# A change to a kernel

A Trainium2 kernel in raw Bass. Each change is traced through the code before it is run; then its result is given, and at the end why.

## The inputs

From the reference program:

~~~python
kernel_name = 'mk_seq_preln_d2_jaxref_r8_bd11f4'
~~~

The reference program's inputs, by name, type and shape:

~~~text
L0_attn_x: float32 [4, 256, 256]
L0_attn_Wqkv: float32 [256, 384]
L0_attn_bqkv: float32 [384]
L0_attn_Wout: float32 [256, 256]
L0_attn_bout: float32 [256]
L0_ffn_gate_w: float32 [32, 256]
L0_ffn_Wg: float32 [32, 256, 96]
L0_ffn_Wu: float32 [32, 256, 96]
L0_ffn_Wd: float32 [32, 96, 256]
L0_ffn_cWg: float32 [16, 256, 128]
L0_ffn_cWu: float32 [16, 256, 128]
L0_ffn_cWd: float32 [16, 128, 256]
L1_attn_w_in: float32 [256, 256]
L1_attn_b_in: float32 [256]
L1_attn_fm_in_w: float32 [1024, 256]
L1_attn_fm_conv_w: float32 [512, 4]
L1_attn_fm_conv_b: float32 [512]
L1_attn_fm_xproj_w: float32 [160, 512]
L1_attn_fm_dt_w: float32 [512, 128]
L1_attn_fm_dt_b: float32 [512]
L1_attn_fm_A_log: float32 [512, 16]
L1_attn_fm_D: float32 [512]
L1_attn_fm_out_w: float32 [256, 512]
L1_attn_bm_in_w: float32 [1024, 256]
L1_attn_bm_conv_w: float32 [512, 4]
L1_attn_bm_conv_b: float32 [512]
L1_attn_bm_xproj_w: float32 [160, 512]
L1_attn_bm_dt_w: float32 [512, 128]
L1_attn_bm_dt_b: float32 [512]
L1_attn_bm_A_log: float32 [512, 16]
L1_attn_bm_D: float32 [512]
L1_attn_bm_out_w: float32 [256, 512]
L1_attn_ln_g: float32 [256]
L1_attn_ln_b: float32 [256]
L1_attn_w_out: float32 [256, 256]
L1_attn_b_out: float32 [256]
L1_ffn_lut: float32 [16]
L1_ffn_gate_idx: int32 [688, 256]
L1_ffn_up_idx: int32 [688, 256]
L1_ffn_down_idx: int32 [256, 688]
~~~

## The kernel

This version passes the check below. Parts that the changes do not touch are left out, as marked.

~~~python
from contextlib import ExitStack
import numpy as np
import concourse.bass as bass
from concourse import mybir
ALU = mybir.AluOpType
ACT = mybir.ActivationFunctionType
AX = mybir.AxisListType
F32 = mybir.dt.float32
F32R = mybir.dt.float32r
U32 = mybir.dt.uint32
I32 = mybir.dt.int32
BF16 = mybir.dt.bfloat16
P = 128
D = 256
KC = D // P
NSEQ, SEQ = 4, 256
T = NSEQ * SEQ
NB = T // P
HALF = 512
NH = T // HALF
# ... lines 21 to 26 left out
NEXP, TOPK, INTER = 32, 4, 96
NCH, CINTER = 16, 128
SMALL = 0.05
NPAIR = NEXP // 2
OVER = T * TOPK // P - 1
TILES = NEXP + OVER
BOTH = 2 * (INTER + CINTER)
SHIFT = 2 * INTER
PW = SHIFT + BOTH
PAIR_W = KC * PW + 3 * D
OVER_W = KC * BOTH + 2 * D
PSLOTS, OSLOTS = 12, 16
XROW = D + 2 * NEXP
# ... lines 40 to 45 stand in the diff
PADC = DCONV - 1
SEGC = SEQ + 2 * PADC
SEGS = SEQ + 1
FI = 688
FB = [(m * P, min(P, FI - m * P)) for m in range((FI + P - 1) // P)]
LUT = 16
FM, UP = FB[-1][0], P // 2
BW = UP + FB[-1][1]
LUTW = KC * (2 * FM + BW) + len(FB) * D
LCH = 865
assert LUTK * LCH >= LUTW
START = 5
class Core:
# ... lines 59 to 63 left out
    def counters(self, prefix, names, by):
        found = [self.sem(prefix + n) for n in names.split()]
# ... lines 66 to 79 left out
    def over(self, name, shape, under, dt=F32, skip=0):
        assert skip + np.prod(shape[1:]) * 4 <= self.size[under.name] and self.size[under.name] % 32 == 0
        return self.nc.alloc_sbuf_tensor_at(name, shape, dt, offset=self.at[under.name] + skip)
    def sb_twice(self, ctx, name, shape, over, over_shape):
# ... lines 84 to 86 left out
        return under, self.nc.alloc_sbuf_tensor_at(over, over_shape, F32R, offset=self.nc.sbuf_base - size)
# ... lines 88 to 91 left out
def keep_awake(e, g, bank, times):
    for _ in range(times):
        e.matmul(bank.rearrange("p (a q) -> p a q", q=P), g.ident[:, :],
                 g.ident[:, :].unsqueeze(1).broadcast_to([P, HALF // P, P]), start=True, stop=True)
def constants(c, g):
    nc = c.nc
    s_set, s_const = c.sem("s_set"), c.sem("s_const")
    with nc.Block() as block:
        @block.gpsimd
        def _(e):
            e.memset(g.ident[:, :], 0.0).then_inc(s_set, 1)
# ... lines 103 to 106 left out
            e.affine_select(out=g.ident[:, :], in_=g.ident[:, :], compare_op=ALU.not_equal, fill=1.0,
                            base=0, pattern=[[-1, P]], channel_multiplier=1).then_inc(s_const, 1)
            e.wait_ge(s_const, 3)
def layernorm(c, g, name, src, feat, loads=None, beside=None, xn=None, table=None):
    nc = c.nc
    sem = lambda n: c.sem(f"{name}_{n}")
    s_stat, s_aggr, s_var, s_sd, s_r, s_xn, s_tp, s_ev = map(sem, "stat aggr var sd r xn tp ev".split())
    with ExitStack() as ctx:
        stats = c.sb(ctx, name + "_stats", [P, NB, 6])
        mv = c.sb(ctx, name + "_mv", [P, NB, 2])
        sm = c.sb(ctx, name + "_sm", [P, 5, NB])
        xn = c.sb(ctx, name + "_xn", [P, NB, D]) if xn is None else xn
        ps = c.ps(ctx, name + "_ps", [P, KC, T])
        var, sd, r, q = (sm[:, i, :] for i in range(4))
        with nc.Block() as block:
# ... lines 122 to 126 left out
            def _(e):
# ... lines 128 to 131 left out
                for n in range(NB):
                    e.wait_ge(s_stat, n + 1)
                    e.bn_aggr(mv[:, n, :], stats[:, n, :]).then_inc(s_aggr, 1)
                e.wait_ge(s_aggr, NB)
                e.tensor_scalar(var, mv[:, :, 1], EPS, None, ALU.add).then_inc(s_var, 1)
                e.wait_ge(s_sd, 1)
                e.reciprocal(r, sd).then_inc(s_r, 1)
                e.wait_ge(s_r, 1)
                e.tensor_tensor(q, r, r, ALU.mult).then_inc(s_r, 1)
                e.wait_ge(s_r, 2)
                e.tensor_tensor(q, q, var, ALU.mult).then_inc(s_r, 1)
                e.wait_ge(s_r, 3)
                e.tensor_scalar(q, q, -0.5, 1.5, ALU.mult, ALU.add).then_inc(s_r, 1)
                e.wait_ge(s_r, 4)
                e.tensor_tensor(r, r, q, ALU.mult).then_inc(s_r, 1)
                e.wait_ge(s_r, 5)
                for n in range(NB):
                    e.tensor_scalar(xn[:, n, :], src[:, n, :], mv[:, n, 0:1], r[:, n:n + 1],
                                    ALU.subtract, ALU.mult).then_inc(s_xn, 1)
                e.wait_ge(s_tp, NB * KC)
                e.tensor_copy(feat[:, 1, :], ps[:, 1, :]).then_inc(s_ev, 1)
            @block.scalar
            def _(e):
                e.wait_ge(s_var, 1)
                e.activation(sd, var, ACT.Sqrt).then_inc(s_sd, 1)
                if table:
                    e.preload_act_table_set(table)
                e.wait_ge(s_tp, NB)
                e.activation(feat[:, 0, :], ps[:, 0, :], ACT.Copy).then_inc(s_ev, 1)
            @block.tensor
            def _(e):
                for k in range(KC):
                    for n in range(NB):
                        e.wait_ge(s_xn, n + 1)
                        e.transpose(ps[:, k, n * P:(n + 1) * P], xn[:, n, k * P:(k + 1) * P],
                                    g.ident[:, :]).then_inc(s_tp, 1)
def attention(c, g, wt, beside):
    nc = c.nc
    sem = c.sem
    s_k, s_q, s_v, s_kh, s_kl, s_qh, s_ql, s_z, s_se, s_ma, s_pk, s_ea, s_ed, s_xb = map(
        sem, [f"at_{n}" for n in "k q v kh kl qh ql z se ma pk ea ed xb".split()])
# ... lines 173 to 176 left out
    s_ex, s_oe, s_pa = c.counters("at_", "ex oe pa", nc.scalar)
# ... lines 178 to 180 left out
    with ExitStack() as ctx:
        qs = c.sb(ctx, "qs", [P, PAIRS, HJ, T], F32R)
        kk = c.sb(ctx, "kk", [P, PAIRS, 2, T], F32R)
        v = c.sb(ctx, "v", [P, NB, KV])
        qh, ql = (c.sb(ctx, n, [P, KC, T], F32R) for n in ("qh", "ql"))
        kh, kl = (c.sb(ctx, n, [KV, T], F32R) for n in ("kh", "kl"))
        vT = c.sb(ctx, "vT", [P, T])
        selq = c.sb(ctx, "selq", [P, 2, KC * PAIRS, P], F32R)
        selk = c.sb(ctx, "selk", [KV, 2, PAIRS, P], F32R)
        only = c.sb(ctx, "only", [P, 2])
# ... lines 191 to 205 left out
        FIRST = len(pieces) // NH
# ... lines 207 to 211 left out
        bank = [t % 4 if t < FIRST + 8 else 1 for t in range(len(pieces))]
# ... lines 213 to 235 left out
        with nc.Block() as block:
# ... lines 237 to 240 left out
            def _(e):
# ... lines 242 to 256 left out
                e.tensor_tensor(g.x[:, :, :], g.x[:, :, :],
                                wt.bout[:, :].unsqueeze(1).broadcast_to([P, NB, D]), ALU.add).then_inc(s_xb, 1)
# ... lines 259 to 282 left out
                def step(b, i):
# ... lines 284 to 291 left out
            def _(e):
# ... lines 293 to 329 left out
                def scores(n, u, s):
# ... lines 331 to 333 left out
                    e.wait_ge(s_ex, START + n - 1)
# ... lines 335 to 371 left out
                def step(b, i):
# ... lines 373 to 388 left out
                all_steps(e, step)
            @block.vector
            def _(e):
                def unpack(t):
                    what, at = pieces[t][0], BANKS[bank[t]]
# ... lines 394 to 408 left out
                e.scalar_tensor_tensor(kl[:, :], kps, wt.bkv[0:KV, 0:1], kh[:, :].bitcast(F32), ALU.add,
                                       ALU.subtract).then_inc(s_kl, 1)
                for i in range(KC):
                    e.wait_ge(s_qh, i + 1)
                    e.scalar_tensor_tensor(ql[:, i, :], qps[i], wt.bq[:, i:i + 1], qh[:, i, :].bitcast(F32), ALU.add,
                                           ALU.subtract).then_inc(s_ql, 1)
# ... lines 415 to 420 left out
                def inverse(n, u, s):
                    e.wait_ge(s_ex, START + n + 1)
                    e.reciprocal(ri[:, u, :], rs[:, u, :]).then_inc(s_ri, 1)
                def copy_out(n, u, s):
                    e.wait_ge(s_pt, START + n + 1)
                    e.wait_ge(s_pv, START + n - 1)
                    kbs = slice(0, QB - u % 2)
                    e.tensor_copy(pT[:, u % 2, kbs, :, :], tps[:, kbs, :, :]).then_inc(s_pe, 1)
                def residual(q, qb):
                    e.wait_ge(s_op, START + q + 1)
                    xs = g.x[:, bass.ds(q, 1), :].rearrange("p a d -> p (a d)")
                    e.tensor_tensor(xs, mps[:, 0:D], xs, ALU.add).then_inc(s_x, 1)
                    e.wait_ge(s_x, START + q + 1)
                    e.bn_stats(g.stats[:, bass.ds(q, 1), :].rearrange("p a d -> p (a d)"), xs).then_inc(s_bn, 1)
                def step(b, i):
# ... lines 436 to 445 left out
                all_steps(e, step)
            @block.scalar
            def _(e):
                def unpack(t):
                    what, at = pieces[t][0], BANKS[bank[t]]
# ... lines 451 to 453 left out
                    if what == "k":
                        _, p, h = pieces[t]
                        for a in range(2):
                            i = e.activation(kk[:, p, a, half(h)], at, ACT.Copy, scale=only[:, a:a + 1])
                        i.then_inc(s_ea, 1)
                    elif what == "v":
                        e.activation(v[:, :, :], at.rearrange("p (n w) -> p n w", n=NB), ACT.Copy).then_inc(s_ea, 1)
                    else:
                        _, p, h, j = pieces[t]
                        e.activation(qs[:, p, j, half(h)], at, ACT.Copy).then_inc(s_ea, 1)
# ... lines 464 to 474 left out
                def second_copy(n, u, s):
                    if u % 2:
                        e.wait_ge(s_pt, START + n + 1)
                        e.wait_ge(s_pv, START + n - 1)
                        e.activation(pT[:, u % 2, 1, :, :], tps[:, 1, :, :], ACT.Copy).then_inc(s_pa, 1)
                def exps(n, u, s):
# ... lines 481 to 486 left out
                    a.then_inc(s_ex, 1)
                def heads_out(q, qb):
                    e.wait_ge(s_pv, START + (q + 1) * HJ)
                    e.wait_ge(s_op, START + q - 1)
                    e.activation(oT[:, qb, :, :].rearrange("p k t -> p (k t)"), ops[:, 0:HP * P],
                                 ACT.Copy).then_inc(s_oe, 1)
                def step(b, i):
# ... lines 494 to 497 left out
                    if at := unit(b, i, SCORES):
                        exps(*at)
                    if at := block_end(b, i, VALUES):
                        heads_out(*at)
                all_steps(e, step)
HIGH = 3.0e38
ROWS_SKIP, W_SKIP = 68160, 8192
# ... lines 505 to 513 stand in the diff
    s_xs = sem("xs_out")
    s_wp2 = [sem(f"ex_wp{i}") for i in range(PSLOTS)]
    s_wo2 = [sem(f"ex_wo{i}") for i in range(OSLOTS)]
    XG = 6
    s_xg = [sem(f"ex_xg{i}") for i in range(XG)]
    s_sc = g.scattered
    s_pl = sem("sl_pl")
    s_z, lut_in, s_lf = sem("ex_z"), sem("ex_lut_in"), sem("ex_lf")
    s_tx, s_xc, s_gu, s_si, s_wm, s_ws, s_a, s_ta, s_ac, s_d, s_yc = map(
        sem, [f"ex_{n}" for n in "tx xc gu si wm ws a ta ac d yc".split()])
    s_eqt, s_leq, s_ad = sem("sl_eqt"), sem("lut_eq"), sem("lut_ad")
    wring = c.sb(ctx, "wring", [P, PSLOTS * PAIR_W])
    lt = c.sb(ctx, "lt", [P, 2, LCH + 3])
    eq = c.sb(ctx, "eq", [P, 4, LCH + 3], BF16)
    lut_i = c.over("lut_i", [P, LUTW], wring, I32, skip=4 * (PSLOTS - 8) * PAIR_W)
    lut_n = c.sb(ctx, "lut_n", [P, LUTK * LCH + 3], BF16)
    xnw = c.sb(ctx, "xnw", [P, NB, XROW])
    mv, sm = c.sb(ctx, "ln2_mv", [P, NB, 2]), c.sb(ctx, "ln2_sm", [P, 4, NB])
    var, sd, r, q = (sm[:, i, :] for i in range(4))
    taken = (PSLOTS - 5) * PAIR_W * 4
    def temporary(name, shape, dt=F32):
        nonlocal taken
        made = c.over(name, shape, wring, dt, skip=taken)
        taken += 4 * int(np.prod(shape[1:]))
        return made
    lg, rest = (temporary(n, [P, NB, NEXP + TOPK]) for n in ("lg", "rest"))
# ... lines 540 to 546 stand in the diff
    at_tile = c.sb(ctx, "at_tile", [P, NB, TOPK, TILES + 1])
    tile_of = temporary("tile_of", [P, NB, TOPK, TILES + 1], F32R)
    plane = temporary("plane", [P, TOPK, TILES + 1])
    far, tsum, spare = (temporary(n, [P, TILES + 1]) for n in ("far", "tsum", "spare"))
    apart = c.over("apart", [P, TOPK, P], lt, skip=4 * T)
    cnt = temporary("cnt", [P, NEXP, 7])
    nfl, ovb, dd = (temporary(n, [P, NEXP]) for n in ("nfl", "ovb", "dd"))
    ones, iop = (c.sb(ctx, n, [P, P]) for n in ("ones", "iop"))
    tri2, ones2 = (c.sb(ctx, n, [P, P], BF16) for n in ("tri2", "ones2"))
    mask2 = c.sb(ctx, "mask2", [P, NB, NEXP], BF16)
    iot, ioe, ioo = c.sb(ctx, "iot", [P, TILES + 1]), c.sb(ctx, "ioe", [P, NEXP]), c.sb(ctx, "ioo", [P, OVER])
    ioh = c.sb(ctx, "ioh", [P, 7])
    e1, e2 = c.sb(ctx, "e1c", [P, NEXP]), c.sb(ctx, "e2c", [P, NEXP])
# ... lines 560 to 563 left out
    cmp = c.over("cmp", [P, OVER, NEXP], lt)
    li, ri = (c.sb(ctx, n, [P, TILES + 1], I32) for n in ("li", "yi"))
    iod = c.sb(ctx, "iod", [P, TOPK + TILES + 1])
    gw, mean, off = c.sb(ctx, "gw", [P, KC, D]), c.sb(ctx, "mean", [P, P]), c.sb(ctx, "off", [P, KC, P])
    xg = c.sb(ctx, "xg", [P, XG, XROW])
    xT = c.sb(ctx, "xT", [P, 2, D])
    si = c.sb(ctx, "si", [P, 2, INTER + CINTER])
    wm, ws = c.sb(ctx, "wm", [P, 2, 2, NEXP]), c.sb(ctx, "wsc", [P, 2, 2])
    a = c.over("a", [P, 2, 2, P], g.feat)
# ... lines 573 to 581 stand in the diff
    rows = [P, TOPK, NB // NH, D]
    g.rows_at, g.w_at = c.at[wring.name] + ROWS_SKIP, c.at[wring.name] + W_SKIP
    g.rows0 = c.over("rows_sum0", rows, wring, skip=ROWS_SKIP)
    g.wh = c.over("wh_in", [P, KC, 2 * DI], wring, F32R, skip=W_SKIP)
    g.wl = c.over("wl_in", [P, KC, 2 * DI], wring, F32R, skip=W_SKIP + 8 * KC * DI)
    win = c.over("win_raw", [P, KC, 2 * DI], wring, skip=4 * 4 * PAIR_W)
    def over_at(i):
# ... lines 589 to 617 left out
    def load_rows(e, parts):
        for i in range(TILES - YB, TILES):
            e.wait_ge(s_sc[i % YB], 16 * (i // YB + 1))
        for j in parts:
            e.dma_start(g.rows0[:, j, :, :], dram["ys"][j * ROWS:j * ROWS + HALF, :]
                        .rearrange("(n p) d -> p n d", p=P)).then_inc(g.rows_in[j], 16)
    with nc.Block() as block:
# ... lines 625 to 649 left out
            load_rows(e, range(TOPK // 2))
        @block.scalar
        def _(e):
            e.wait_ge(s_var, 1)
            e.activation(sd, var, ACT.Sqrt).then_inc(s_sd, 1)
            e.preload_act_table_set("exp_and_others")
            for b in range(NB // 2):
# ... lines 657 to 665 stand in the diff
            for k in range(KC):
                e.activation(off[:, k, :], mean[:, :], ACT.Identity, scale=wt.ln[:, 1, k:k + 1]).then_inc(s_of, 1)
            e.wait_ge(s_sh, 1)
# ... lines 669 to 675 stand in the diff
                for n in some:
                    e.wait_ge(s_eqt, n + 1)
                    e.activation(tile_of[:, n, :, :], at_tile[:, n, :, :], ACT.Identity,
                                 scale=tokm[:, n:n + 1]).then_inc(s_bv, 1)
            for i, n in enumerate(range(NB - BY_ACT, NB)):
                if i:
                    by_token(range(NB // 2 - 1))
# ... lines 683 to 690 left out
            for k in range(LUTK):
                w = min((k + 1) * LCH, LUTW)
                e.activation(lut_n[:, k * LCH:w], lut_i[:, k * LCH:w], ACT.Copy).then_inc(s_lf, 1)
            def copy_x(t):
# ... lines 695 to 697 left out
                e.activation(xT[:, t % 2, :], xps[:, t % 2, 0:D], ACT.Copy).then_inc(s_xc, 1)
            def silu(t):
# ... lines 700 to 702 left out
                if second(t):
                    e.activation(si[:, t % 2, INTER:], gups[:, t % 2, 0:CINTER], ACT.Silu)
                    e.activation(si[:, t % 2, 0:INTER], gups[:, t % 2, BOTH - INTER:BOTH], ACT.Silu).then_inc(s_si, 1)
                else:
                    e.activation(si[:, t % 2, :], gups[:, t % 2, INTER:SHIFT + CINTER], ACT.Silu).then_inc(s_si, 1)
            def copy_a(t):
# ... lines 709 to 711 left out
                e.activation(aT[:, t % 2, :, :].rearrange("p k t -> p (k t)"), aps[:, t % 2, 0:2 * P],
                             ACT.Copy).then_inc(s_ac, 1)
            def copy_y(t):
# ... lines 715 to 717 left out
                e.activation(y[:, t % YB, :], yps[:, t % 2, 0:D], ACT.Copy).then_inc(s_yc, 1)
# ... lines 719 to 731 left out
        def _(e):
            for n in range(NB):
                e.bn_aggr(mv[:, n, :], g.stats[:, n, :]).then_inc(s_aggr, 1)
            e.wait_ge(s_aggr, NB)
            e.tensor_scalar(var, mv[:, :, 1], EPS, None, ALU.add).then_inc(s_var, 1)
            e.wait_ge(s_sd, 1)
            e.reciprocal(r, sd).then_inc(s_r, 1)
            e.wait_ge(s_r, 1)
            e.tensor_tensor(q, r, r, ALU.mult).then_inc(s_r, 1)
            e.wait_ge(s_r, 2)
            e.tensor_tensor(q, q, var, ALU.mult).then_inc(s_r, 1)
            e.wait_ge(s_r, 3)
            e.tensor_scalar(q, q, -0.5, 1.5, ALU.mult, ALU.add).then_inc(s_r, 1)
# ... lines 745 to 761 stand in the diff
            for n in range(NB):
                e.match_replace(rest[:, n, :], m8[:, n, :], lg[:, n, :], -HIGH).then_inc(s_mr, 1)
            e.wait_ge(s_mr, NB)
            e.tensor_scalar(mask2[:, :, :], rest[:, :, 0:NEXP], -HIGH, None, ALU.is_equal).then_inc(s_mk, 1)
            e.wait_ge(s_ex, 1)
            e.scalar_tensor_tensor(me[:, :, :], rest[:, :, 0:NEXP], -HIGH, xp[:, :, :], ALU.is_equal,
# ... lines 768 to 787 stand in the diff
            e.tensor_tensor_scan(ovend[:, :], ones[:, 0:NEXP], nfl[:, :], 0.0, ALU.mult, ALU.add).then_inc(s_sl, 1)
            e.wait_ge(s_sl, 3)
            e.tensor_tensor(ovb[:, :], ovend[:, :], nfl[:, :], ALU.subtract).then_inc(s_sl, 1)
            e.wait_ge(s_sl, 4)
            e.scalar_tensor_tensor(dd[:, :], ovb[:, :], float(P), e2[:, :], ALU.mult, ALU.add).then_inc(s_sl, 1)
            e.wait_ge(s_sl, 5)
            e.scalar_tensor_tensor(t1[:, :, :], rps[:, 0:NB, :], float(P), dd[:, :].unsqueeze(1)
                                   .broadcast_to([P, NB, NEXP]), ALU.is_ge, ALU.mult).then_inc(s_sl, 1)
            e.wait_ge(s_sl, 6)
            e.tensor_tensor(t1[:, :, :], rps[:, 0:NB, :], t1[:, :, :], ALU.add).then_inc(s_sl, 1)
            e.wait_ge(s_sl, 7)
            e.tensor_tensor(t2[:, :, :], t1[:, :, :], mask2[:, :, :], ALU.mult).then_inc(s_sl, 1)
            e.wait_ge(s_sl, 8)
            e.wait_ge(s_cc, 1)
            e.tensor_tensor(key[:, :, :], t2[:, :, :], e1m[:, :, :], ALU.add).then_inc(s_sl, 1)
            e.wait_ge(s_sl, 9)
            for n in range(NB):
                e.max(v8[:, n, :], key[:, n, :]).then_inc(s_sl, 1)
            e.wait_ge(s_sl, 17)
            e.tensor_scalar(slot[:, :, :], v8[:, :, 0:TOPK], 1.0, None, ALU.subtract).then_inc(s_sl, 1)
            e.wait_ge(s_sl, 18)
            e.tensor_scalar(slot[:, :, :], slot[:, :, :], P - 1, None, ALU.bitwise_and).then_inc(s_sl, 1)
            e.wait_ge(s_sl, 19)
            e.tensor_copy(lane[:, :, :], slot[:, :, :]).then_inc(s_sl, 1)
            e.wait_ge(s_sl, 20)
            e.scalar_tensor_tensor(tl[:, :, :], v8[:, :, 0:TOPK], 1.0, lane[:, :, :], ALU.subtract,
                                   ALU.subtract).then_inc(s_sl, 1)
            e.tensor_scalar(lneg[:, :, :], lane[:, :, :], -1.0, None, ALU.mult).then_inc(s_va, 1)
            e.wait_ge(s_sl, 21)
            for n in range(NB):
                if n < NB - BY_ACT:
                    e.tensor_tensor(place_of[:, n, :, :], iop[:, :].unsqueeze(1).broadcast_to([P, TOPK, P]),
                                    lane[:, n, :].unsqueeze(2).broadcast_to([P, TOPK, P]), ALU.is_equal).then_inc(s_av, 1)
                wide = [P, TOPK, TILES + 1]
                e.tensor_tensor(at_tile[:, n, :, :], iot[:, :].unsqueeze(1).broadcast_to(wide),
                                tl[:, n, :].unsqueeze(2).broadcast_to(wide), ALU.is_equal).then_inc(s_eqt, 1)
# ... lines 824 to 829 left out
            e.scalar_tensor_tensor(li[:, :], tsum[:, :], float(T), far[:, :], ALU.add, ALU.add).then_inc(s_li, 1)
            e.wait_ge(s_pl, 1)
            e.tensor_tensor(plane[:, :, :], plane[:, :, :], iod[:, 0:TOPK].unsqueeze(2).broadcast_to([P, TOPK, TILES + 1]),
# ... lines 833 to 841 left out
            e.wait_ge(s_wp, 1)
            e.tensor_tensor(wt.w_out[:, :, :], gw[:, :, :], wps[:, 0:1, :].broadcast_to([P, KC, D]),
                            ALU.subtract).then_inc(s_wo, 1)
            e.scalar_tensor_tensor(wt.b_out[:, :], wps[:, 1, :], float(D), wt.b_out[:, :], ALU.mult,
                                   ALU.add).then_inc(s_wo, 1)
            e.tensor_tensor(cmp[:, :, :], ovend[:, :].unsqueeze(1).broadcast_to([P, OVER, NEXP]),
                            ioo[:, :].unsqueeze(2).broadcast_to([P, OVER, NEXP]), ALU.is_le).then_inc(s_ox, 1)
# ... lines 849 to 854 left out
            e.tensor_tensor(own[:, :, :], ioe[:, :].unsqueeze(1).broadcast_to([P, OVER, NEXP]),
                            ovx[:, :].unsqueeze(2).broadcast_to([P, OVER, NEXP]), ALU.is_equal).then_inc(s_eq, 1)
            def chosen(t):
# ... lines 858 to 863 left out
                e.tensor_tensor(wm[:, b, :, :], xg[:, t % XG, D:].rearrange("p (a e) -> p a e", a=2),
                                own[:, i, :].unsqueeze(1).broadcast_to([P, 2, NEXP]), ALU.mult).then_inc(s_wm, 1)
                e.wait_ge(s_wm, i + 1)
                e.tensor_reduce(ws[:, b, :], wm[:, b, :, :], AX.X, ALU.add).then_inc(s_ws, 1)
            def hidden(t):
# ... lines 869 to 881 left out
                e.scalar_tensor_tensor(a[:, b, 0, 0:INTER], gups[:, b, ul:ul + INTER], w1, si[:, b, 0:INTER],
                                       ALU.mult, ALU.mult)
                e.scalar_tensor_tensor(a[:, b, 1, :], gups[:, b, us:us + CINTER], w2, si[:, b, INTER:],
# ... lines 885 to 923 left out
            for i, p in enumerate(WPARTS):
                e.wait_ge(g.s_wh, i + 1)
                e.tensor_tensor(g.wl[:, :, p], win[:, :, p], g.wh[:, :, p].bitcast(F32), ALU.subtract).then_inc(g.s_wl, 1)
        @block.gpsimd
        def _(e):
            small = dict(allow_small_or_imprecise_dtypes=True)
            e.memset(lg[:, :, NEXP:], HIGH).then_inc(s_pad, 1)
            e.memset(mean[:, :], 1.0 / D).then_inc(s_1d, 1)
            e.memset(ones[:, :], 1.0).then_inc(s_k1, 1)
            e.wait_ge(s_k1, 1)
            e.tensor_copy(ones2[:, :], ones[:, :]).then_inc(s_k1, 1)
            e.affine_select(out=iop[:, :], in_=ones[:, :], compare_op=ALU.is_gt, fill=0.0, base=0, pattern=[[1, P]],
                            channel_multiplier=-1).then_inc(s_k1, 1)
            e.wait_ge(s_k1, 3)
            e.tensor_copy(tri2[:, :], iop[:, :]).then_inc(s_k1, 1)
            e.wait_ge(s_k1, 4)
            e.iota(e1[:, :], [[P, NEXP]], base=1, channel_multiplier=0, **small).then_inc(s_k1, 1)
            e.iota(e2[:, :], [[-P, NEXP]], base=(NEXP - 1) * P, channel_multiplier=0, **small).then_inc(s_k1, 1)
            e.iota(ioh[:, :], [[P, 7]], base=P, channel_multiplier=0, **small).then_inc(s_k1, 1)
            e.iota(iop[:, :], [[1, P]], base=0, channel_multiplier=0, **small).then_inc(s_k1, 1)
            e.iota(iot[:, :], [[P, TILES + 1]], base=0, channel_multiplier=0, **small).then_inc(s_k1, 1)
            e.iota(tokm[:, :], [[P, NB]], base=-T, channel_multiplier=1, **small).then_inc(s_k1, 1)
            e.iota(iod[:, :], [[0, (TOPK + TILES + 1) // YB], [ROWS, YB]], base=0, channel_multiplier=0, **small).then_inc(s_k1, 1)
            e.iota(lastrow[:, :], [[1, 1]], base=0, channel_multiplier=1, **small).then_inc(s_k1, 1)
# ... lines 948 to 959 stand in the diff
                    e.wait_ge(s_a, t - XG + 1)
                e.indirect_dma_start(xg[:, t % XG, :], None, dram["xs"],
                                     bass.IndirectOffsetOnAxis(ap=li[:, t:t + 1], axis=0)).then_inc(s_xg[t % XG], 16)
            def scatter(t):
                e.wait_ge(s_yc, t + 1)
                if t == 0:
                    e.wait_ge(s_ri, 1)
# ... lines 967 to 971 left out
                if s + XG < TILES:
                    gather(s + XG)
                if 0 <= s - 3:
                    scatter(s - 3)
            e.memset(wm[:, 0, 0, 0:1], 0.0)
        @block.tensor
        def _(e):
# ... lines 979 to 1009 stand in the diff
            e.matmul(rps[:, 1:, :], ones2[:, :], mask2[:, 0, :].unsqueeze(1).broadcast_to([P, NB, NEXP]), start=True,
                     stop=False, skip_group_check=True)
            e.matmul(rps[:, 1:NB, :], tri2[:, :], mask2[:, 1:, :], start=False, stop=False, skip_group_check=True)
            for n in range(1, NB):
# ... lines 1014 to 1022 stand in the diff
                else:
                    e.wait_ge(s_ap, 2 * TOPK * (n - NB + BY_ACT + 1))
                e.wait_ge(s_bv, n + 1)
                for j in range(TOPK):
                    mm = e.matmul(sps[:, j, :], place_of[:, n, j, :], tile_of[:, n, j, :], start=n + j == 0,
                                  stop=n == NB - 1 and j == TOPK - 1, skip_group_check=True)
            mm.then_inc(s_ls, 1)
            keep_awake(e, g, gups[:, 1, :], 4)
            def turn_x(t):
# ... lines 1032 to 1034 left out
                for k in range(KC):
                    mm = e.transpose(xps[:, t % 2, k * P:(k + 1) * P], xg[:, t % XG, k * P:(k + 1) * P], g.ident[:, :])
                mm.then_inc(s_tx, 1)
            def gate_up(t):
# ... lines 1039 to 1044 left out
                for k in range(KC):
                    mm = e.matmul(gups[:, t % 2, 0:BOTH], xT[:, t % 2, k * P:(k + 1) * P], both[k], start=k == 0,
                                  stop=k == KC - 1)
                mm.then_inc(s_gu, 1)
            def turn_a(t):
# ... lines 1050 to 1052 left out
                for k in range(2):
                    mm = e.transpose(aps[:, t % 2, k * P:(k + 1) * P], a[:, t % 2, k, :], g.ident[:, :])
# ... lines 1055 to 1077 left out
NHS = HALF // SEQ
# ... lines 1079 to 1082 left out
BROWS, CROWS = 3, 5
# ... lines 1084 to 1089 left out
LPARTS = [slice(i * LUTW // 8, (i + 1) * LUTW // 8) for i in range(8)]
WPARTS = [slice(i * D, (i + 1) * D) for i in range(2 * DI // D)]
# ... lines 1092 to 1096 left out
class Side:
    def __init__(self, program):
        self.program, self.due = program, -1
    def advance(self, step):
        while self.due <= step:
# ... lines 1102 to 1136 left out
def dt_weights(e, dram, dr, sc):
    e.dma_start(sc.xp[:, :, :], dram[dr + "_xproj_wT"].rearrange("(k p) n -> p k n", p=P)).then_inc(sc.xp_in, 16)
    e.dma_start(sc.dtw[:, :], dram[dr + "_dt_wT"]).then_inc(sc.xp_in, 16)
def mamba(c, g, dram, wt, ws, acc, hh, hl, xn, sc, first_weights):
    nc = c.nc
    sem = lambda n: c.sem("mb_" + n)
    by_seq = lambda ap: ap.rearrange("p (b s) -> p b s", s=SEQ)
    s_ys = g.rows_in + [sem(f"ys{i}") for i in range(TOPK)]
    s_yx = [sem(f"yx{h}") for h in range(NH)]
    s_st, s_ag, s_va, s_sd, s_in1, s_xn, s_tp, s_ft = map(sem, "st ag va sd in1 xn tp ft".split())
    s_in, s_h, s_hh, s_hl, s_wp = map(sem, "in h hh hl wp".split())
    s_wh, s_wl = g.s_wh, g.s_wl
    s_pad, s_A, s_dg, s_res, s_lh, s_ll = map(sem, "pad A dg res lh ll".split())
    s_x, s_raw, s_c, s_cv, s_z, s_zc, s_xi, s_sz = map(sem, "x raw c cv z zc xi sz".split())
    s_tap, s_cs = sem("tap"), sem("cs")
    s_nt = sem("nt")
    s_xb, s_bcc, s_bc, s_xl, s_lr, s_dm, s_ab, s_e1, s_ln, s_mx, s_dt, s_dtc, s_u = map(
        sem, "xb bcc bc xl lr dm ab e1 ln mx dt dtc u".split())
    s_uf, s_s0 = sem("uf"), sem("s0")
    s_rb, s_rc = ([sem(f"row_{n}{i}") for i in range(w)] for n, w in (("b", BROWS), ("c", CROWS)))
    s_dd, s_yt, s_yb = map(sem, "dd yt yb".split())
    s_da, s_ub, s_sc, s_hv, s_hp, s_av, s_ap, s_sk, s_g, s_om, s_oa = map(
        sem, "da ub sc hv hp av ap sk g om oa".split())
    xi, sz, dt, u, raw, e1 = sc.xi, sc.sz, sc.dt, sc.u, sc.raw, sc.e1
    RB, RC, uB, hS, hV, hP = sc.RB, sc.RC, sc.uB, sc.hS, sc.hV, sc.hP
    with ExitStack() as ctx:
        ya = [c.ps(ctx, f"ya{i}", [P, HALF]) for i in range(2)]
# ... lines 1164 to 1172 left out
        HB = NB // NH
        mv, sm = c.sb(ctx, "ln3_mv", [P, NB, 2]), c.sb(ctx, "ln3_sm", [P, 4, NB])
# ... lines 1175 to 1196 left out
        def conv_tensor(e, k, m):
# ... lines 1198 to 1200 left out
            for t in range(PADC):
# ... lines 1202 to 1204 left out
                mm = e.matmul(S1[:, :], sc.dg[:, m, t, :], raw[:, m % 2, :, o:o + SEQ], start=False, stop=t == PADC - 1,
                              skip_group_check=True)
            mm.then_inc(s_c, 1)
        def project_tensor(e, k):
            e.wait_ge(s_wl, len(WPARTS) * (k // 2 + 1))
            e.wait_ge(s_hl, KC * min(k + 1, NH))
# ... lines 1211 to 1291 left out
        def sum_tensor(e, k, d):
            e.wait_ge(s_mx, DB * k + d + 1)
            e.wait_ge(s_ln, DB * k + d + 1)
            e.matmul(DTB[d][:, :], g.ident[:, :], u[:, d, :], start=False, stop=True,
                     skip_group_check=True).then_inc(s_dt, 1)
# ... lines 1297 to 1311 left out
        def last_out_tensor(e):
# ... lines 1313 to 1316 left out
            for m in range(KC):
                for q in range(2):
                    e.matmul(LB[m][:, :], sc.wo[:, q, m * P:(m + 1) * P], sz[:, k % 2, q, :], start=q == 0, stop=False,
                             skip_group_check=True)
# ... lines 1321 to 1399 left out
        def skip(e, pair, b):
# ... lines 1401 to 1408 left out
            if pair == LASTPAIR:
                mm = e.matmul(ya[b][:, :], sc.dgd[:, d, :], xi[:, seg % 2, d, :], start=True, stop=False,
                              skip_group_check=True)
            else:
                for q in range(HALF // P):
                    at = slice(q * P, (q + 1) * P)
                    mm = e.matmul(ya[b][:, at], xi[:, seg % 2, d, at], sc.dgd[:, d, :], start=q == 0, stop=False,
                                  skip_group_check=True)
# ... lines 1417 to 1703 left out
        with nc.Block() as block:
# ... lines 1705 to 1850 left out
            def _(e):
# ... lines 1852 to 1859 left out
                def gate(pair, b):
# ... lines 1861 to 1885 left out
                def normal(h):
                    var, sd, r, q = (sm[:, i, h * HB:(h + 1) * HB] for i in range(4))
# ... lines 1888 to 2053 left out
def finish(c, g, out, wt, acc, lh, ll):
    nc = c.nc
    sem = lambda n: c.sem("fo_" + n)
    s_t, s_z, s_bs, s_ag, s_va, s_ln, s_r, s_nw, s_x, s_xn, s_tp, s_hi, s_lo = map(
        sem, "t z bs ag va ln r nw x xn tp hi lo".split())
    s_g, s_u, s_si, s_a, s_ah, s_al, s_y, s_xo, s_o = map(sem, "g u si a ah al y xo o".split())
    M, HB = len(FB), NB // NH
# ... lines 2061 to 2064 left out
    with ExitStack() as ctx:
        (gh, uh, bh, dh), (gl, ul, bl, dl) = views(lh), views(ll)
        xh, xl = (c.sb(ctx, n, [P, KC, T], F32R) for n in ("ff_xh", "ff_xl"))
        xn = c.sb(ctx, "ff_xn", [P, NB, D])
        st, mv = c.sb(ctx, "fo_st", [P, 2, NB, 6]), c.sb(ctx, "fo_mv", [P, 2, NB, 2])
# ... lines 2070 to 2287 left out
def build(nc, dram, out):
    with ExitStack() as ctx:
# ... lines 2290 to 2292 left out
        g.feat = c.sb(ctx, "feat", [P, KC, T])
        g.lutw = c.sb(ctx, "lutw", [P, LUTK * LCH])
        g.ident = c.sb(ctx, "ident", [P, P])
# ... lines 2296 to 2298 left out
        dram["xs"] = nc.dram_tensor("x_rows", (ROWS, XROW), F32, kind="Internal").ap()
        dram["ys"] = nc.dram_tensor("y_rows", (TOPK * ROWS, D), F32, kind="Internal").ap()
        dram["bc"] = nc.dram_tensor("bc_rows", (2 * DS, T), F32, kind="Internal").ap()
        wt = Shared()
        chunks = lambda name: dram[name].rearrange("(k p) n -> p k n", p=P)
        wt.gate, wt.w_in, wt.w_out = (c.sb(ctx, n, [P, KC, w]) for n, w in
                                      (("gate", NEXP), ("w_in", D), ("w_out", D)))
        wt.b_in, wt.b_out = c.sb(ctx, "b_in", [P, KC]), c.sb(ctx, "b_out", [P, D])
        wt.ln = c.sb(ctx, "ln_gb", [P, 2, KC])
# ... lines 2308 to 2312 left out
        wt.at_in, wt.late_in, wt.zero_in = c.kept("at_in"), c.kept("late_in"), c.kept("zero_in")
        at = ctx.enter_context(ExitStack())
        wt.wq, wt.wkv = (c.sb(at, n, [P, KC, w]) for n, w in (("wq", D), ("wkv", 2 * KV)))
        wt.wout = c.sb(at, "wout", [P, HJ // 2, D])
        wt.bq, wt.bkv, wt.bout = (c.sb(at, n, [P, w]) for n, w in (("bq", KC), ("bkv", 1), ("bout", D)))
# ... lines 2318 to 2352 left out
        with ExitStack() as mm:
# ... lines 2354 to 2392 left out
            xn = c.over("ln3_xn", [P, NB, D], sc.u)
            mamba(c, g, dram, wt, [wf, wb], acc, hh, hl, xn, sc, first_weights)
        finish(c, g, out, wt, acc, lh, ll)
def kernel(**inputs):
# ... lines 2397 to 2406 left out
    lg, lu, sg, su = (by_feature(f["L0_ffn_" + n]) for n in ("Wg", "Wu", "cWg", "cWu"))
    ld, sd = full_rows(f["L0_ffn_Wd"]), f["L0_ffn_cWd"]
# ... lines 2409 to 2416 left out
    gate, up = f["L1_ffn_gate_idx"], f["L1_ffn_up_idx"]
# ... lines 2418 to 2442 left out
    dram = {k[3:]: nc.dram_tensor(k, v.shape, mybir.dt.from_np(v.dtype), kind="ExternalInput").ap()
# ... lines 2444 to 2448 left out
~~~

## The check

Each version is built for the chip and then run in the instruction-level simulator with its race detector on. The run must end, and the outputs must be finite and agree with the reference within bounds. A version can fail by a data race, a semaphore race, a deadlock, NaN or inf, wrong values, a read of memory that it has not written, or a refusal by the build. The simulator fills memory that was never written with NaN and refuses most reads of bytes that still belong to an earlier tile.

## Change 1, to the kernel above

~~~diff
--- before.py
+++ after.py
@@ -40,6 +40,7 @@
 ROWS = T + P
 YB = 4
 LUTK = 5
+BY_POOL = 6
 BY_ACT = 2
 DI, DS, DCONV, DTR = 512, 16, 4, 128
 DB = DI // P
@@ -505,9 +506,9 @@
 WIN_FREE = 50
 def experts(c, g, dram, wt, ctx):
     nc, sem = c.nc, c.sem
-    s_aggr, s_var, s_sd, s_r, s_xn, s_tp, s_ft = map(sem, [f"ln2_{n}" for n in "aggr var sd r xn tp ft".split()])
-    s_lt, s_lT, s_lg, s_pad, s_le, s_m8, s_mr, s_mk, s_sh, s_ex, s_me, s_sm, s_rc, s_cw, s_rk = map(
-        sem, [f"rt_{n}" for n in "lt lT lg pad le m8 mr mk sh ex me sm rc cw rk".split()])
+    s_aggr, s_var, s_sd, s_r, s_xn, s_xp, s_tp, s_ft = map(sem, [f"ln2_{n}" for n in "aggr var sd r xn xp tp ft".split()])
+    s_lg, s_pad, s_le, s_m8, s_mr, s_mk, s_sh, s_ex, s_me, s_sm, s_rc, s_cw, s_rk = map(
+        sem, [f"rt_{n}" for n in "lg pad le m8 mr mk sh ex me sm rc cw rk".split()])
     s_1d, s_gw, s_of, s_wp, s_wo, s_k1, s_cc = map(sem, [f"rt_{n}" for n in "1d gw of wp wo k1 cc".split()])
     s_sl, s_va = sem("sl_steps"), sem("sl_va")
     s_av, s_ap, s_bv, s_ls, s_ts, s_ri, s_li, s_ox, s_oi, s_eq = map(sem, [f"sl_{n}" for n in "av ap bv ls ts ri li ox oi eq".split()])
@@ -540,7 +541,6 @@
     m8, v8 = temporary("m8", [P, NB, 8]), temporary("v8", [P, NB, 8])
     xp, me, t1, t2, e1m, key = (temporary(n, [P, NB, NEXP]) for n in ("xp", "me", "t1", "t2", "e1m", "key"))
     rsm = temporary("rsm", [P, 2, NB])
-    lT = c.over("lgT", [NEXP, T], lt)
     lane, lneg, tl = (temporary(n, [P, NB, TOPK]) for n in ("lane", "lneg", "tl"))
     slot = temporary("slot", [P, NB, TOPK], I32)
     place_of = temporary("place_of", [P, NB, TOPK, P], F32R)
@@ -573,9 +573,9 @@
     aT = c.over("aT", [P, 2, 2, P], g.feat, skip=4 * 512)
     y = c.over("y", [P, YB, D], g.feat, skip=4 * 1024)
     xps, gups, aps, yps = (c.ps(ctx, n, [P, 2, HALF]) for n in ("xps", "gups", "aps", "yps"))
-    ltps = aps[0:NEXP, :, :]
     lps = xps[:, 0, 0:NB * NEXP].rearrange("p (n e) -> p n e", n=NB)
     rps = xps[:, 1, 0:(NB + 1) * NEXP].rearrange("p (n e) -> p n e", e=NEXP)
+    xs_rows = dram["xs"][0:T, :].rearrange("(n p) d -> p n d", p=P)
     wps = yps[:, 0, :].rearrange("p (a d) -> p a d", a=2)
     sps = yps[:, 1, 0:TOPK * (TILES + 1)].rearrange("p (j t) -> p j t", j=TOPK)
     turned = [gups[:, 0, :], gups[:, 1, :], yps[:, 0, :], yps[:, 1, :]]
@@ -657,9 +657,10 @@
                 e.wait_ge(s_tp, b + 1)
                 e.activation(g.feat[:, :, 2 * b * P:(2 * b + 2) * P], turned[b].rearrange("p (k t) -> p k t", k=KC),
                              ACT.Copy).then_inc(s_ft, 1)
+            e.wait_ge(s_xn, BY_POOL)
+            e.wait_ge(s_xp, NB - BY_POOL)
+            e.dma_start(xs_rows[:, :, 0:D], xnw[:, :, 0:D]).then_inc(s_xs, 16)
             e.wait_ge(wt.late_in, wt.late_n)
-            e.wait_ge(s_lt, 1)
-            e.activation(lT[:, 0:HALF], ltps[:, 0, :], ACT.Copy).then_inc(s_lT, 1)
             for k in range(KC):
                 e.activation(gw[:, k, :], wt.w_out[:, k, :], ACT.Identity, scale=wt.ln[:, 0, k:k + 1]).then_inc(s_gw, 1)
             e.wait_ge(s_1d, 1)
@@ -669,7 +670,7 @@
             e.activation(xp[:, :, :], xp[:, :, :], ACT.Exp).then_inc(s_ex, 1)
             e.preload_act_table_set("silu_and_others")
             e.wait_ge(s_cw, 2)
-            e.dma_start(dram["xs"][0:T, :].rearrange("(n p) d -> p n d", p=P), xnw[:, :, :]).then_inc(s_xs, 16)
+            e.dma_start(xs_rows[:, :, D:], xnw[:, :, D:]).then_inc(s_xs, 16)
             e.wait_ge(s_k1, 14)
             e.wait_ge(s_va, 1)
             def by_token(some):
@@ -745,17 +746,17 @@
             e.wait_ge(s_r, 4)
             e.tensor_tensor(r, r, q, ALU.mult).then_inc(s_r, 1)
             e.wait_ge(s_r, 5)
-            for n in range(NB):
+            for n in range(BY_POOL):
                 e.tensor_scalar(xnw[:, n, 0:D], g.x[:, n, :], mv[:, n, 0:1], r[:, n:n + 1],
                                 ALU.subtract, ALU.mult).then_inc(s_xn, 1)
-            e.wait_ge(s_lt, 2)
-            e.tensor_copy(lT[:, HALF:], ltps[:, 1, :]).then_inc(s_lT, 1)
-            e.wait_ge(s_lg, 1)
             e.wait_ge(s_pad, 1)
-            e.tensor_copy(lg[:, :, 0:NEXP], lps).then_inc(s_le, 1)
-            e.wait_ge(s_le, 1)
-            for n in range(NB):
-                e.max(m8[:, n, :], lg[:, n, :]).then_inc(s_m8, 1)
+            for h in range(NH):
+                some = slice(h * NB // NH, (h + 1) * NB // NH)
+                e.wait_ge(s_lg, h + 1)
+                e.tensor_copy(lg[:, some, 0:NEXP], lps[:, some, :]).then_inc(s_le, 1)
+                e.wait_ge(s_le, h + 1)
+                for n in range(NB)[some]:
+                    e.max(m8[:, n, :], lg[:, n, :]).then_inc(s_m8, 1)
             e.wait_ge(s_m8, NB)
             e.tensor_tensor(xp[:, :, :], lg[:, :, 0:NEXP], m8[:, :, TOPK:TOPK + 1].broadcast_to([P, NB, NEXP]),
                             ALU.subtract).then_inc(s_sh, 1)
@@ -768,20 +769,12 @@
                                    ALU.mult).then_inc(s_me, 1)
             e.wait_ge(s_me, 1)
             e.tensor_reduce(rsm[:, 0, :], me[:, :, :], AX.X, ALU.add).then_inc(s_sm, 1)
-            e.wait_ge(s_sm, 1)
-            e.reciprocal(rsm[:, 1, :], rsm[:, 0, :]).then_inc(s_rc, 1)
-            e.wait_ge(s_rc, 1)
-            e.tensor_tensor(xnw[:, :, D:D + NEXP], me[:, :, :], rsm[:, 1, :].unsqueeze(2)
-                            .broadcast_to([P, NB, NEXP]), ALU.mult).then_inc(s_cw, 1)
-            e.wait_ge(s_cw, 1)
-            e.tensor_scalar(xnw[:, :, D + NEXP:], xnw[:, :, D:D + NEXP], SMALL, None, ALU.mult).then_inc(s_cw, 1)
             e.wait_ge(s_k1, 14)
-            e.wait_ge(s_mk, 1)
-            e.tensor_tensor(e1m[:, :, :], mask2[:, :, :], e1[:, :].unsqueeze(1).broadcast_to([P, NB, NEXP]),
-                            ALU.mult).then_inc(s_cc, 1)
             e.wait_ge(s_rk, 1)
             e.tensor_tensor(cnt[:, :, :], rps[:, NB, :].unsqueeze(2).broadcast_to([P, NEXP, 7]),
                             ioh[:, :].unsqueeze(1).broadcast_to([P, NEXP, 7]), ALU.is_gt).then_inc(s_sl, 1)
+            e.wait_ge(s_sm, 1)
+            e.reciprocal(rsm[:, 1, :], rsm[:, 0, :]).then_inc(s_rc, 1)
             e.wait_ge(s_sl, 1)
             e.tensor_reduce(nfl[:, :], cnt[:, :, :], AX.X, ALU.add).then_inc(s_sl, 1)
             e.wait_ge(s_sl, 2)
@@ -948,12 +941,24 @@
             e.iota(ioo[:, :], [[1, OVER]], base=0, channel_multiplier=0, **small).then_inc(s_k1, 1)
             e.iota(ioe[:, :], [[1, NEXP]], base=0, channel_multiplier=0, **small).then_inc(s_k1, 1)
             e.memset(lut_n[:, LUTW:], 0.0).then_inc(s_z, 1)
-            e.wait_ge(s_ft, NB // 2)
-            e.wait_ge(s_lg, 1)
+            e.wait_ge(s_r, 5)
+            for n in range(BY_POOL, NB):
+                e.tensor_scalar(xnw[:, n, 0:D], g.x[:, n, :], mv[:, n, 0:1], r[:, n:n + 1],
+                                ALU.subtract, ALU.mult).then_inc(s_xp, 1)
+            e.wait_ge(s_lg, NH)
             for b in range(2):
                 e.memset(a[:, b, 0, INTER:], 0.0).then_inc(s_z, 1)
+            e.wait_ge(s_mk, 1)
+            e.wait_ge(s_k1, 14)
+            e.tensor_tensor(e1m[:, :, :], mask2[:, :, :], e1[:, :].unsqueeze(1).broadcast_to([P, NB, NEXP]),
+                            ALU.mult).then_inc(s_cc, 1)
+            e.wait_ge(s_rc, 1)
+            e.tensor_tensor(xnw[:, :, D:D + NEXP], me[:, :, :], rsm[:, 1, :].unsqueeze(2)
+                            .broadcast_to([P, NB, NEXP]), ALU.mult).then_inc(s_cw, 1)
+            e.wait_ge(s_cw, 1)
+            e.tensor_scalar(xnw[:, :, D + NEXP:], xnw[:, :, D:D + NEXP], SMALL, None, ALU.mult).then_inc(s_cw, 1)
             e.wait_ge(s_li, 1)
-            e.wait_ge(s_xs, 16)
+            e.wait_ge(s_xs, 32)
             e.wait_ge(wt.zero_in, wt.zero_n)
             def gather(t):
                 if t >= XG:
@@ -979,31 +984,20 @@
             keep_awake(e, g, aps[:, 1, :], 3)
             for b in range(NB // 2):
                 for n in range(2 * b, 2 * b + 2):
-                    e.wait_ge(s_xn, n + 1)
+                    e.wait_ge(s_xn, n + 1) if n < BY_POOL else e.wait_ge(s_xp, n - BY_POOL + 1)
                     for k in range(KC):
                         o = k * 2 * P + n % 2 * P
                         mm = e.transpose(turned[b][:, o:o + P], xnw[:, n, k * P:(k + 1) * P], g.ident[:, :])
                 mm.then_inc(s_tp, 1)
             e.wait_ge(wt.late_in, wt.late_n)
-            for h in range(NH):
-                e.wait_ge(s_ft, NB // 4 * (h + 1))
+            for n in range(NB):
+                e.wait_ge(s_ft, n // 2 + 1)
                 for k in range(KC):
-                    mm = e.matmul(ltps[:, h, :], wt.gate[:, k, :], g.feat[:, k, h * HALF:(h + 1) * HALF], start=k == 0,
-                                  stop=k == KC - 1)
-                mm.then_inc(s_lt, 1)
-            for n in range(NB):
-                if n % (NB // NH) == 0:
-                    e.wait_ge(s_lT, NH)
-                mm = e.transpose(lps[:, n, :], lT[:, n * P:(n + 1) * P], g.ident[0:NEXP, 0:NEXP])
-            mm.then_inc(s_lg, 1)
-            e.wait_ge(s_gw, KC)
-            e.wait_ge(s_1d, 1)
-            for k in range(KC):
-                e.matmul(wps[:, 0, :], mean[:, :], gw[:, k, :], start=k == 0, stop=k == KC - 1)
-            e.wait_ge(s_of, KC)
-            for k in range(KC):
-                mm = e.matmul(wps[:, 1, :], off[:, k, :], wt.w_out[:, k, :], start=k == 0, stop=k == KC - 1)
-            mm.then_inc(s_wp, 1)
+                    mm = e.matmul(lps[:, n, :], g.feat[:, k, n * P:(n + 1) * P], wt.gate[:, k, :], start=k == 0,
+                                  stop=k == KC - 1, skip_group_check=True)
+                if n % (NB // NH) == NB // NH - 1:
+                    mm.then_inc(s_lg, 1)
+            keep_awake(e, g, aps[:, 1, :], 1)
             e.wait_ge(s_k1, 4)
             e.wait_ge(s_mk, 1)
             e.matmul(rps[:, 0, :], tri2[:, :], mask2[:, 0, :], start=True, stop=False, skip_group_check=True)
@@ -1014,9 +1008,17 @@
                 mm = e.matmul(rps[:, n + 1:, :], ones2[:, :], mask2[:, n, :].unsqueeze(1).broadcast_to([P, NB - n, NEXP]),
                               start=False, stop=n == NB - 1, skip_group_check=True)
             mm.then_inc(s_rk, 1)
-            keep_awake(e, g, gups[:, 1, :], 2)
-            e.wait_ge(s_sl, 9)
-            keep_awake(e, g, gups[:, 1, :], 2)
+            e.wait_ge(s_gw, KC)
+            e.wait_ge(s_1d, 1)
+            for k in range(KC):
+                e.matmul(wps[:, 0, :], mean[:, :], gw[:, k, :], start=k == 0, stop=k == KC - 1)
+            e.wait_ge(s_of, KC)
+            for k in range(KC):
+                mm = e.matmul(wps[:, 1, :], off[:, k, :], wt.w_out[:, k, :], start=k == 0, stop=k == KC - 1)
+            mm.then_inc(s_wp, 1)
+            for step in (3, 6, 9, 13):
+                e.wait_ge(s_sl, step)
+                keep_awake(e, g, gups[:, 1, :], 1)
             for n in range(NB):
                 if n < NB - BY_ACT:
                     e.wait_ge(s_av, n + 1)
~~~

### Trace

1. The hunks, in order.
- `BY_POOL = 6` is added.
- Semaphores: `s_xp` is new, `s_lt` and `s_lT` go.
- `lT` (SBUF over `lt`) and `ltps` (PSUM in `aps`) are removed. `xs_rows` is a view of `dram["xs"][0:T]`.
- Scalar: a new DMA of `xnw[:, :, 0:D]` after `s_xn >= 6`, `s_xp >= 2`. The `lT` copy goes. The later DMA carries only `xnw[:, :, D:]`. Both add 16 to `s_xs`.
- Vector: normalises blocks 0 to 5 only. It copies `lps` to `lg` in two halves on `s_lg >= h + 1`.
- Vector: the `xnw[:, :, D:]` weights and `e1m` leave. The reciprocal moves after `cnt`.
- GpSimd: normalises blocks 6 and 7, waits `s_lg >= NH`, computes `e1m` and the weights, waits `s_xs >= 32`.
- Tensor: the transposes wait on `s_xn` or `s_xp`. Logits are written directly into `lps[:, n, :]`. The `wps` matmuls move after `s_rk`, and the `keep_awake` calls change.

2. Constants. T = 1024, NB = 8, NH = 2, KC = 2, NEXP = 32. `lps = xps[:, 0, 0:256]` spans 256 fp32, 1024 bytes. `xps` is `[P, 2, 512]`, so `xps[:, 0, :]` is one 2 KiB bank, and all eight blocks of `lps` lie in it on all 128 partitions.

3. Normalisation split. Vector raises `s_xn` to 6 and GpSimd raises `s_xp` to 2 after `wait_ge(s_r, 5)`. That wait covers `r`, and `mv` through the `s_aggr` and `s_var` chain.
- Tensor: n = 5 waits `s_xn >= 6`, n = 6 waits `s_xp >= 1`, n = 7 waits `s_xp >= 2`.
- The GpSimd operands `xnw`, `g.x`, `mv` and `sm` are all SBUF, which is legal for that engine.
- The new DMA waits for both full counts before reading `xnw[:, :, 0:D]`. Closed.

4. Two DMAs on `s_xs`. The only printed wait is `wait_ge(s_xs, 32)`, the sum of both, so no partial count can meet it. The destinations are columns 0:256 and 256:320 of the rows, which are disjoint. The second DMA waits `s_cw >= 2`, now raised twice by GpSimd alone.

5. Logit matmul, shapes and flags. The stationary operand `g.feat[:, k, n*128:(n+1)*128]` is [128, 128], the moving operand `wt.gate[:, k, :]` is [128, 32], and the output is [128, 32].
- `wait_ge(s_ft, n // 2 + 1)`: n = 0 needs 1, n = 7 needs 4, matching the scalar copy of tokens 2b·128 to (2b+2)·128.
- Each group runs k = 0 (start) and then k = 1 before the next group starts. The Trainium skill, PSUM — Partial Sum Buffer, states that a first matmul clears the bits of the bank and not the data, so finished blocks keep their values.

6. When `s_lg` rises. `n % 4 == 3` holds at n = 3 and n = 7, so `s_lg` becomes 1 after block 3 and 2 after block 7. Between them TensorE issues eight matmuls for n = 4 to 7 into `lps[:, 4:8, :]`, columns 128 to 255 of the bank. Their only waits are `s_ft >= 3` and `s_ft >= 4`, raised by the scalar engine.

7. The vector read. For h = 0, `wait_ge(s_lg, 1)` is followed by `tensor_copy(lg[:, 0:4, 0:NEXP], lps[:, 0:4, :])`, reading columns 0 to 127 of the same bank on all four quadrants. Does anything order this read against the matmuls of n = 4 to 7?
- Vector side: it has waited for `s_pad >= 1` and `s_lg >= 1` only. Neither follows the n = 4 matmul.
- Tensor side: the loop `for n in range(NB)` is printed whole and holds no wait on `s_le` or `s_m8`. `s_ft` comes from scalar copies that wait on `s_tp`, which depends on vector work earlier than the copy. The next tensor wait that follows the copy is `s_mk`, after the loop.
- Before the change, the single copy waited `s_lg >= 1`, raised after the last of all eight transposes into `lps`.

The same PSUM page states that a TensorE write and a VectorE read on one bank and quadrant collide even at disjoint columns, and that guarding must go by bank. The h = 0 copy and the writes of blocks 4 to 7 are unordered on bank `xps[:, 0]`. This is a PSUM bank conflict, and the missing order holds on every schedule.

8. The h = 1 copy waits `s_lg >= 2`, after all logit matmuls. The following `keep_awake` writes `aps[:, 1, :]` and `rps` lies in `xps[:, 1]`, both other banks. No conflict for the second half.

9. Waits removed with `lT`. `s_lt` and `s_lT` had no other printed users. GpSimd loses `wait_ge(s_ft, 4)` before the `memset` of `a`, which lies over `g.feat`. `s_lg >= 2` follows the n = 7 matmul, which waited `s_ft >= 4` and is the last printed reader of `g.feat`. Matmuls complete in program order, as the PSUM page also states, so the memset is covered.

10. Moved GpSimd work.
- `e1m` waits `s_mk >= 1` for `mask2` and `s_k1 >= 14` for `e1`. The printed increments are 4 plus 8 plus 2 iotas, which gives 14. Vector reads `e1m` after `s_cc >= 1`.
- The weights wait `s_rc >= 1`. The reciprocal followed `s_sm >= 1`, which followed `s_me >= 1`, so `me` and `rsm[:, 1]` are written.
- Deadlock? Vector raises `s_mk` and `s_rc` before it waits on `s_cc`. Scalar waits `s_cw >= 2` before `by_token`, and `s_cw` needs only `s_rc`. GpSimd waits `s_li` after that. No cycle appears.

11. Moved `wps` matmuls. They write `yps[:, 0]`, which is `turned[2]`, read by the scalar copy with `s_ft = 3`; TensorE has already waited `s_ft >= 4`. `s_gw` and `s_of` come from scalar before `s_sh`, with no dependence on `s_wp`. Vector reads `wps` after `s_wp >= 1`. The later `sps` matmuls target `yps[:, 1]`, another bank.

12. `keep_awake` on `s_sl` steps 3, 6, 9 and 13. `s_sl` is raised by vector alone and reaches 21. Steps up to 13 need `s_rk` and `s_cc`, both raised without these tensor waits. The target `gups[:, 1]` is `turned[1]`, already read at `s_ft = 2`. Vector reads `rps` after `s_rk >= 1`, while TensorE writes only `yps` and `gups` banks.

13. Weighing. The counts, the DMA split, the moved GpSimd work and the accumulation flags all close on printed lines, and no operand looks illegal for the build. One fault stands: the first-half `tensor_copy` out of `lps` is released at `s_lg = 1` while the matmuls of blocks 4 to 7 write the same bank with no semaphore between them. The bytes are disjoint, so a detector going by address alone would let it through with right values. The check counts a PSUM bank conflict as a race, so the forecast is a failure by data race on `xps[:, 0]`.

Verdict before the run: it fails with a data race (chance of passing: 17 in 100).

### Result

The version failed with a data race.

~~~text
PsumBankConflict: PSUM bank conflict (core 0): DVE READ(xps) and the earlier PE WRITE(xps) both use PSUM bank 0, partitions 0-31, and nothing orders them: the earlier instruction is PE instruction #703 and engine DVE is only synchronized with PE instructions through #695.
Prior Instruction I-4380 :  PE Matmult out=[dt.float32@xps_set+224:[[1024, 128], [1, 32]]] in=[dt.float32@gate_set+32:[[64, 128], [1, 32]], dt.float32@feat_set+1920:[[2048, 128], [1, 128]]] start_tensor_calc=False stop_tensor_calc=True tile_size=(128, 128) tile_position=(0, 0)  update:S[rt_lg]++1
Current Instruction I-2786 : DVE TensorCopy wait:S[rt_lg]>=1 out=[dt.float32@lg_1382_set:[[288, 128], [36, 4], [1, 32]]] in=[dt.float32@xps_set:[[1024, 128], [1, 128]]]  update:S[rt_le]++1
~~~

## Trying a fix

Step 7 found it: the PE write of `rt_lg`, #703, is block 7 at `xps`+224, and the DVE copy released by `S[rt_lg]>=1` is synchronized only through #695. Each half needs its own bank; `xps[:, 1]` is free until `rps`, whose writes follow `s_mk`.

~~~diff
--- before.py
+++ after.py
@@ -574,5 +574,5 @@
     y = c.over("y", [P, YB, D], g.feat, skip=4 * 1024)
     xps, gups, aps, yps = (c.ps(ctx, n, [P, 2, HALF]) for n in ("xps", "gups", "aps", "yps"))
-    lps = xps[:, 0, 0:NB * NEXP].rearrange("p (n e) -> p n e", n=NB)
+    lps = xps[:, :, 0:NB // NH * NEXP].rearrange("p h (n e) -> p h n e", e=NEXP)
     rps = xps[:, 1, 0:(NB + 1) * NEXP].rearrange("p (n e) -> p n e", e=NEXP)
     xs_rows = dram["xs"][0:T, :].rearrange("(n p) d -> p n d", p=P)
@@ -754,5 +754,5 @@
                 some = slice(h * NB // NH, (h + 1) * NB // NH)
                 e.wait_ge(s_lg, h + 1)
-                e.tensor_copy(lg[:, some, 0:NEXP], lps[:, some, :]).then_inc(s_le, 1)
+                e.tensor_copy(lg[:, some, 0:NEXP], lps[:, h, :, :]).then_inc(s_le, 1)
                 e.wait_ge(s_le, h + 1)
                 for n in range(NB)[some]:
@@ -994,5 +994,6 @@
                 e.wait_ge(s_ft, n // 2 + 1)
                 for k in range(KC):
-                    mm = e.matmul(lps[:, n, :], g.feat[:, k, n * P:(n + 1) * P], wt.gate[:, k, :], start=k == 0,
+                    mm = e.matmul(lps[:, n // (NB // NH), n % (NB // NH), :], g.feat[:, k, n * P:(n + 1) * P],
+                                  wt.gate[:, k, :], start=k == 0,
                                   stop=k == KC - 1, skip_group_check=True)
                 if n % (NB // NH) == NB // NH - 1:
~~~

Blocks 4 to 7 now write `xps[:, 1]` while the first copy reads `xps[:, 0]`. The second copy waits for both halves, and `rps` reuses its bank only after `s_mk`, which follows that copy. Each half uses 128 of 512 columns. The remaining risks are a left-out use of `lps` with its old shape and a second fault in the moved work. Both seem small, so a pass is likely. Chance of passing: 86 in 100.

The patched version passed the check.

The pass confirms that separate banks for the two logit halves remove the conflict; the patched version was not run on a chip. It cures the fault and keeps the early first copy, giving up no overlap. "Each half needs its own bank" is too strong: making both copies wait for `s_lg >= NH` in the `for h in range(NH)` loop would also order them, at the price of that early start. The forecast's left-out use of `lps` was a guess, and none showed.

## Why change 1 failed

The rule comes from the Trainium skill, PSUM — Partial Sum Buffer: two engines must not use one bank and quadrant unordered, even at disjoint columns. In the kernel before the change, the single copy waited on `s_lg >= 1`, raised after all eight transposes.

By that page a chip is harmed when the accesses overlap in time: `PSUM_COLLISION`, status 1004, wrong read data (not run).

The trace in hindsight. Step 7 decided it, on the bank count of step 2 and the eight matmuls of step 6. The doubt in step 13 is settled: the detector goes by bank.

Step 7, "waited for `s_pad >= 1` and `s_lg >= 1` only", is false: vector also waited on `s_aggr >= 8`, `s_sd >= 1` and `s_r >= 5`; none follows the n = 4 matmul.

Step 10, "`s_cw` needs only `s_rc`", is false: GpSimd first waits on `s_r >= 5`, `s_lg >= 2`, `s_mk >= 1` and `s_k1 >= 14`. The patched version keeps these lines and ends.

Step 3 called `g.x` SBUF from an unprinted allocation. Step 13's "right values" was not run.

To carry over. When one PSUM evacuation is split so that part of it starts before the last matmul, compute the bank of each part. The early read must lie in a different bank (or quadrant) from the matmuls still to come, or be ordered with them by a semaphore; disjoint columns are not enough.
